# A change to a kernel

A Trainium2 kernel in raw Bass. Each change is traced through the code before it is run; then its result is given, and at the end why.

## The inputs

The reference program's inputs, by name, type and shape:

~~~text
L0_attn_x: float32 [4, 512, 128]
L0_attn_norm1_w: float32 [128]
L0_attn_norm2_w: float32 [128]
L0_attn_in_proj_w: float32 [640, 128]
L0_attn_out_proj_w: float32 [128, 128]
L0_attn_fc_w: float32 [512, 128]
L0_attn_proj_w: float32 [128, 512]
L0_ffn_w_up: float32 [512, 128]
L0_ffn_w_down: float32 [128, 512]
L1_attn_q_heads: float32 [128, 128]
L1_attn_k_heads: float32 [128, 128]
L1_attn_v_heads: float32 [128, 128]
L1_attn_output_proj: float32 [128, 128]
L1_ffn_router_w: float32 [128, 8]
L1_ffn_w1: float32 [8, 128, 512]
L1_ffn_b1: float32 [8, 512]
L1_ffn_w2: float32 [8, 512, 128]
L1_ffn_b2: float32 [8, 128]
L1_ffn_sw1: float32 [128, 512]
L1_ffn_sb1: float32 [512]
L1_ffn_sw2: float32 [512, 128]
L1_ffn_sb2: float32 [128]
L2_attn_W_qkv: float32 [128, 384]
L2_attn_b_qkv: float32 [384]
L2_attn_W_proj: float32 [128, 128]
L2_attn_b_proj: float32 [128]
L2_ffn_Win: float32 [128, 64]
L2_ffn_bin_: float32 [64]
L2_ffn_W1: float32 [64, 16]
L2_ffn_b1: float32 [64, 16]
L2_ffn_W2: float32 [64, 16]
L2_ffn_b2: float32 [64]
L2_ffn_Wout: float32 [64, 128]
L2_ffn_bout: float32 [128]
L3_attn_w_qkv: float32 [128, 384]
L3_attn_w_out: float32 [128, 128]
L3_attn_b_out: float32 [128]
L3_attn_void_q: float32 [1, 16, 1, 8]
L3_attn_void_k: float32 [1, 16, 1, 8]
L3_attn_void_v: float32 [1, 16, 1, 8]
L3_attn_attention_trace: float32 [16, 1, 1]
L3_attn_temperature_factor: float32 [16, 1, 1]
L3_ffn_ln_gamma: float32 [128]
L3_ffn_ln_beta: float32 [128]
L3_ffn_router_w: float32 [8, 128]
L3_ffn_gate_up_w: float32 [8, 512, 128]
L3_ffn_down_w: float32 [8, 128, 256]
~~~

## The kernel

This version passes the check below. Parts that the changes do not touch are left out, as marked.

~~~python
from contextlib import ExitStack
import numpy as np
import concourse.bass as bass
from concourse import mybir
F32 = mybir.dt.float32
BF16 = mybir.dt.bfloat16
U32 = mybir.dt.uint32
I32 = mybir.dt.int32
ALU = mybir.AluOpType
ACT = mybir.ActivationFunctionType
AX = mybir.AxisListType
P = 128
D = 128
B, S = 4, 512
NT = B * S // P
CT = S // P
H, HD = 16, 8
G, R = 4, 4
E = 8
SCAN = 64
CAP = 640
ROW = D + 1
NOWHERE = 4 * B * S
ET = CAP // P
HALF = CAP // 2
SLOTS = E * CAP
ROW3 = D + 2
PARTS3 = 2
TOKENS3 = B * S // PARTS3
TILES = 2 * NT // PARTS3 + E - 1
# ... lines 31 to 43 stand in the diff
GROUP1 = [range(0, 8), range(8, 12), range(12, 16)]
INSIDE1_SLOTS = {"tr": 39, "out": 41, "st": 42, "ln": 45, "r.tr": 47, "lg": 49}
GATE1_SLOTS = {82: 4, 84: 4, 85: 4, 86: 4, 87: 5, 89: 4, 90: 4, 91: 4, 115: 2, 117: 4, 118: 4, 119: 4, 120: 5, 122: 4, 123: 4, 124: 4}
EXP1_SLOTS, POS1_SLOTS, GATE1_FROM = {83: 0, 116: 1}, {89: 0, 122: 1}, {0: 0, 115: 1}
FIRST1_SLOTS = {**{93 + j: [j] for j in range(8)}, **{125 + j: [8 + j] for j in range(4)}}
SECOND1_SLOTS = {**{105 + j: [j] for j in range(8)}, 132: [8, 9], 133: [10, 11]}
# ... lines 50 to 61 stand in the diff
RES = float(1.0 / np.sqrt(2.0))
EPS32 = float(np.finfo(np.float32).eps)
NEG = -1.0e30
# ... lines 65 to 68 left out
NJ = 8
WHOLE = B
# ... lines 71 to 75 left out
def numbered(name, n):
    return " ".join(f"{name}{i}" for i in range(n))
# ... lines 78 to 82 left out
VECTOR_STEPS = words(" ".join([
    "m.ss m.xn m.cl m.cut m.heads m.cut0 m.pre m.inv m.u m.uu m.mem m.qn m.y0 m.y1 m.y2 m.y m.x1 m.ss2 m.xn2",
    "m.t m.tot", NORM_V.format("m"), "t.rcp t.xn t.ssp t.rcp2 t.tot", NORM_V.format("t"), PREP_V.format("p1"),
    "o1.tot", NORM_V.format("o1"), "r1.lg sh.t sh.y x0.y x0.y4 x1.y0 x1.y1 x1.y2 x1.y x1.y4",
    "cb.a cb.tot", NORM_V.format("cb"), PREP_V.format("p2"),
    "o2.tot", NORM_V.format("o2"), "ch.tot", NORM_V.format("ch"), PREP_V.format("p3"), "p3.vs",
    "o3.tot o3.bn o3.mv r3.lg o3.ln",
    "e.first e.tot", NORM_V.format("e")]))
# ... lines 91 to 100 stand in the diff
    "o2.tr o2.out ch.tr ch.s ch.out p3.tr p3.q p3.k p3.v p3.vs o3.tr o3.out r3.tr r3.lg"]))
PICK = "{0}max {0}eq {0}rank {0}best {0}pick"
CHOICES = ("{0}max {0}sub {0}sum {0}rcp {0}prob {0}amax {0}aeq {0}arank {0}abest {0}apick {0}not {0}rest {0}bmax {0}beq {0}brank {0}bbest {0}bpick "
           "{0}one {0}two {0}k1 {0}at1 {0}p2 {0}s2 {0}own1 {0}slot1 {0}to1 {0}k2 {0}at2 {0}own2 {0}slot2 {0}to2")
GATES = " ".join(["{0}max {0}sub {0}sum {0}eps {0}rcp {0}prob {0}clip", PICK.format("{0}a"), "{0}m1 {0}rest", PICK.format("{0}b"),
                  "{0}both {0}m2 {0}s0 {0}s1 {0}at{1} {0}o0 {0}o1 {0}d0 {0}d1 {0}to"])
TILE_STEPS = "{0}n {0}le {0}to {0}ge {0}e {0}expert {0}w {0}own {0}skip {0}at {0}row"
# ... lines 108 to 135 left out
    def __init__(self, sem, engine, chunk_steps, whole_steps, last_only=()):
# ... lines 137 to 140 left out
    def did(self, c, name):
        assert self.order[c][self.count[c]] == name, (c, name, self.order[c][self.count[c]])
        self.count[c] += 1
        return self.sems[c], 1
    def at(self, c, name):
        return self.sems[c], self.number[c][name]
def taken(steps, turns):
    at, ramp = [0] * B, -LEAD
# ... lines 149 to 157 left out
def build_program(nc, args, out):
    ctx = ExitStack()
    with ctx:
        def sb(name, shape, dt=F32):
            return ctx.enter_context(nc.sbuf_tensor(name, shape, dt))
        def sem(name):
            return ctx.enter_context(nc.semaphore(name))
        V = Steps(sem, "vector", VECTOR_STEPS, VECTOR_WHOLE, words("x1.y0 x1.y1 x1.y2"))
        A = Steps(sem, "scalar", SCALAR_STEPS, SCALAR_WHOLE)
        PO = Steps(sem, "gpsimd", GPSIMD_STEPS, GPSIMD_WHOLE)
        T = Steps(sem, "tensor", TENSOR_STEPS, TENSOR_WHOLE, words("o1.tr o1.out r1.tr r1.lg x1.o0 x1.o1 x1.o2 o3.tr o3.out r3.tr r3.lg"))
        vec, act, pool, pe, sp = nc.vector, nc.scalar, nc.gpsimd, nc.tensor, nc.sync
        LANE = 8192
        arena = sb("arena", [P, B * LANE])
        X = sb("X", [P, NT, ROW])
        VPAD = sb("VPAD", [P, UNITS * CT * R * 32])
        W0 = sb("W0", [P, 3584])
        PS = ctx.enter_context(nc.psum_tensor("PS", [P, 8, 512], F32))
        def view(base, at, shape, dt=F32, parts=P):
            n = int(np.prod(shape)) * (2 if dt == BF16 else 4) // 4
            v = base[0:parts, at:at + n]
            if dt == BF16:
                v = v.bitcast(BF16)
            names = " ".join("abcd"[:len(shape)])
            return v.rearrange(f"p ({names}) -> p {names}", **{"abcd"[i]: shape[i] for i in range(len(shape))})
        def flat(t):
            return t.rearrange("p a b -> p (a b)")
        def bank(i):
            return PS[:, i, :]
# ... lines 187 to 217 left out
        lanes = [Lane(c) for c in range(B)]
        slot_at = [lanes[s // 2].big + 2048 * (s % 2) for s in range(NB)]
        OQ = [view(arena, slot_at[s], [R, S], BF16) for s in range(NB)]
        OK = [view(arena, slot_at[s] + 1024, [R, S], BF16) for s in range(NB)]
        operands = [view(arena, lanes[c].big, [2, 2 * R * S], BF16) for c in range(2)]
        max_at = [lanes[0].big + 4096, lanes[1].big + 4096, 0, LANE]
        MQK = [view(arena, max_at[s], [2 * S], BF16) for s in range(NB)]
        MQ = [view(arena, max_at[s], [S], BF16) for s in range(NB)]
        MK = [view(arena, max_at[s] + 256, [S], BF16) for s in range(NB)]
        PB = view(arena, lanes[2].big, [2, R, S])
        VP = view(VPAD, 0, [UNITS, CT, R * 32]).rearrange("p u j (r d) -> p u j r d", r=R)
        W1E = view(VPAD, 0, [E, 512])
        W2E = view(VPAD, 4096, [E, 4, D])
# ... lines 231 to 243 stand in the diff
        X2 = [view(arena, 3 * LANE + 1024 + ROW * j if j < 3 else 3 * LANE, [ROW]) for j in range(CT)]
        s1w, s2w = view(arena, lanes[0].tail, [512]), view(arena, lanes[1].tail, [4, D])
        eb2 = [view(arena, lanes[2 + e // 4].tail + D * (e % 4), [D]) for e in range(E)]
        masks = ("causal_kq", "causal_qk", "alibi_kq", "alibi_qk", "tri")
        cst = {n: view(VPAD, 2048 + P * i, [P]) for i, n in enumerate(masks)}
        cst["ident"], cst["headmean"] = sb("c_ident", [P, P])[:], sb("c_headmean", [P, P])[:]
        bf = {n: sb("b_" + n, [P, P], BF16) for n in ("ident",) + masks}
        ident = cst["ident"]
# ... lines 252 to 276 left out
        rw3, lng = sb("rw3", [P, E]), sb("lng", [P, 2])
        steps3, upto, tile3 = sb("steps3", [P, 16]), sb("upto", [P, E, E]), sb("tile3", [P, 1 + PARTS3, TILES])
        base3, share3, place3 = sb("base3", [P, 2 * PARTS3, E]), sb("share3", [P, 2, NT]), sb("place3", [P, 2, NT])
        to3, name3 = sb("to3", [P, 2, NT], U32), sb("name3", [P, NBACK], U32)
        need, passed, weigh = sb("need", [P, E]), sb("passed", [P, E]), sb("weigh", [P, E])
        counts, expert, begin = sb("counts", [P, E, 16]), sb("expert", [P, TILES]), sb("begin", [P, TILES])
        ahead, own3 = sb("ahead", [P, TILES, E]), sb("own3", [P, TILES, E])
        expert_at, row_at = sb("expert_at", [P, PARTS3 * TILES], I32), sb("row_at", [P, PARTS3 * TILES], I32)
# ... lines 285 to 292 left out
        rows16 = nc.dram_tensor("rows16", (2, NLIN + 2, S), BF16, kind="Internal").ap()
        max_rows16 = nc.dram_tensor("max_rows16", (3, 8, S), BF16, kind="Internal").ap()
        out_tiles = out.rearrange("b (j p) d -> p (b j) d", p=P)
# ... lines 296 to 308 stand in the diff
        rows_in, blanked = [sem(f"rows_in{c}") for c in range(2)], [sem(f"blanked{c}") for c in range(2)]
        max_spilled, score_spilled = [sem(f"max_spilled{c}") for c in range(B)], [sem(f"score_spilled{c}") for c in range(B)]
        max_in = [sem(f"max_in{s}") for s in range(NB)]
        score_in = [sem(f"score_in{s}") for s in range(NB)]
        image_rows, blank_rows = sem("image_rows"), sem("blank_rows")
        max_row = [sem(f"max_row{s}") for s in range(NB)]
        ring_filled, ring_free, scored, exped = (sem(n) for n in ("ring_filled", "ring_free", "scored", "exped"))
        valued, evacuated, max_high, max_low, inverted = (
            sem(n) for n in ("valued", "evacuated", "max_high", "max_low", "inverted"))
        void_low, void_max, void_sum, void_exp, void_part, void_added = (
            sem(n) for n in ("void_low", "void_max", "void_sum", "void_exp", "void_part", "void_added"))
        token_in = sem("token_in")
        scattered, gathered = [sem(f"scattered{n}") for n in range(3)], [sem(f"gathered{c}") for c in range(B)]
        expert_x, returned, expert_w = [sem(f"expert_x{k}") for k in range(B)], [sem(f"returned{k}") for k in range(B)], sem("expert_w")
        out_done = sem("out_done")
# ... lines 324 to 345 left out
        ring_use, ring_freed, score_use = {}, [], {}
# ... lines 347 to 395 left out
        def sync_program():
            def load(s, dst, src):
                sp.dma_start(dst, src).then_inc(s, 16)
# ... lines 399 to 527 left out
            for c in range(B):
                sp.wait_ge(*T.at(c, "p1.tr"))
# ... lines 530 to 536 left out
            sp.wait_ge(valued, UNITS * CT)
            expert1_later_weights(1)
            for k in range(B):
                sp.wait_ge(returned[k], 16 * 2 * ET)
            for c in range(B):
                for n in range(2):
                    load(gathered[c], lanes[c].found[:, n], rows_y.rearrange("(n c j p) d -> n c p j d", n=2, c=B, p=P)[n, c])
# ... lines 544 to 549 stand in the diff
                    sp.wait_ge(returned3[i], 16 * (((part + 1) * TILES - 1 - i) // NBACK + 1))
                for c in range(part * B // PARTS3, (part + 1) * B // PARTS3):
                    for n in range(2):
                        load(found3[c], lanes[c].found[:, n], rows_y.rearrange("(n c j p) d -> n c p j d", n=2, c=B, p=P)[n, c])
            def store(c):
                sp.wait_ge(*V.at(c, "e.ln"))
                sp.dma_start(out_tiles[:, c * CT:(c + 1) * CT, :], lanes[c].X).then_inc(out_done, 16)
            def rows_behind(part, experts):
                sp.wait_ge(*V.at(WHOLE, f"t{part}.tail"))
                for e in experts:
                    at = nc.values_load(tail_at[0:1, part * E + e:part * E + e + 1], engines=[mybir.EngineType.SP], min_val=0, max_val=SLOTS3 - P,
                                        skip_runtime_bounds_check_because="a count is at most the tokens of the part")
                    load(zeroed3[part], slots3[bass.ds(at, P)], zeros[:])
            rows_behind(0, range(E))
            for t in range(ALL3):
# ... lines 565 to 567 left out
                if t % TILES == 0:
                    for g, tiles in enumerate(GROUP3):
                        if GROUP_PART[g] == part:
                            sp.wait_ge(scattered3[g], 16 * 2 * len(tiles))
# ... lines 572 to 578 stand in the diff
                load(tile_in[t % NTILE], x3[t % NTILE], slots3[bass.ds(at, P)])
                if t == 40:
                    rows_back(0)
# ... lines 582 to 586 left out
            sp.wait_ge(out_done, 16 * B)
        def tensor_program():
# ... lines 589 to 594 left out
            def token_major(c, b, lhs, rhs, nf, name):
                for j in range(CT):
                    for f in range(nf):
                        mm = pe.matmul(PS[:, b, j * D:(j + 1) * D], lhs(f, j), rhs(f), start=(f == 0), stop=(f == nf - 1))
# ... lines 599 to 622 left out
            def layer0(slot):
                pe.wait_ge(ident_in, 16)
                for step, c in taken(LAYER0_TENSOR, LAYER0_TENSOR_TURNS):
# ... lines 626 to 692 left out
                    elif step == "sum":
                        pe.wait_ge(*PO.at(c, "t.s1"))
                        for j in range(CT):
                            mm = pe.matmul(PS[:, L.B, j:j + 1], L.hsq[:, 0, j * P:(j + 1) * P], ones[:, 0:1], start=True, stop=True)
# ... lines 697 to 705 left out
            def attention(a):
# ... lines 707 to 721 left out
                def maxima(job):
# ... lines 723 to 729 left out
                    for i in range(2):
                        rows = slice(32 * (2 * rp + i), 32 * (2 * rp + i) + 32)
                        mm = pe.matmul(PS[:, b + i, 0:nk], MQ[s][rows, qt * P:(qt + 1) * P], MK[s][rows, 0:nk], start=True, stop=True)
                    if o["qk"]:
                        for i in range(2):
                            mm = pe.matmul(PS[:, b + i, qt * P:(qt + 1) * P], bf["ident"][:], bf[o["qk"]][:],
# ... lines 736 to 856 left out
            def out3(c, b, w):
                for j in range(CT):
                    mm = pe.matmul(PS[:, b, j * D:(j + 1) * D], lanes[c].xT[:, j * P:(j + 1) * P], w, start=True, stop=True)
                return mm
            def logits3(c, b, w):
                for j in range(CT):
                    mm = pe.matmul(PS[:, b, j * E:(j + 1) * E], lanes[c].xT[:, j * P:(j + 1) * P], w[:], start=True, stop=True)
# ... lines 864 to 928 left out
            def expert1_tile(e, j):
# ... lines 930 to 934 left out
                for f in range(4):
                    mm = pe.matmul(expert1_out(e, j), lanes[k].eh[:, f, j * P:(j + 1) * P], W2E[:, e, f, :], start=(f == 0), stop=(f == 3))
# ... lines 937 to 948 left out
            def void_scores(c):
                L = lanes[c]
                pe.wait_ge(*A.at(c, "p3.k"))
                for j in range(CT):
                    mm = pe.matmul(PS[:, L.A, j * H:(j + 1) * H], L.xT[:, j * P:(j + 1) * P], vkw[:], start=True, stop=True)
# ... lines 954 to 1002 left out
            def places3(g):
                tiles, first = GROUP3[g], GROUP_PART[g] * NT // 2
                n = len(tiles)
                pos = PS[:, counts_bank(g), 0:n * E + E].rearrange("p (j e) -> p j e", e=E)
                mm = pe.matmul(pos[:, 0:n], bf["tri"][:], M1b[:, tiles.start:tiles.stop], start=True, stop=True)
                for j in range(first, tiles.stop - 1):
                    i = max(j - tiles.start + 1, 0)
                    mm = pe.matmul(pos[:, i:n], onesb[:], M1b[:, j:j + 1].broadcast_to([P, n - i, E]),
                                   start=False, stop=True, skip_group_check=True)
                for j in range(first, tiles.stop if g != 1 else first):
                    mm = pe.matmul(pos[:, n], onesb[:], M1b[:, j], start=(j == first), stop=(j == tiles.stop - 1))
                return mm
            def last_chunk3(step):
                c, b = 3, lanes[3].A
                if step == "tr":
                    turn3(b, lanes[c].O).then_inc(*T.did(c, "o3.tr"))
                elif step == "out":
                    pe.wait_ge(*A.at(c, "o3.xT"))
                    out3(c, b, w3o).then_inc(*T.did(c, "o3.out"))
                elif step == "r.tr":
                    pe.wait_ge(*A.at(c, "r3.ln"))
                    turn3(b, lanes[c].rows[:, 0, :, 0:D]).then_inc(*T.did(c, "r3.tr"))
                elif step == "lg":
                    pe.wait_ge(*A.at(c, "r3.xT"))
                    logits3(c, b, rw3).then_inc(*T.did(c, "r3.lg"))
                elif step == "pos2":
# ... lines 1029 to 1073 stand in the diff
            layer0(attend[0])
            for t in rest(LAYER0_TENSOR_TURNS):
                attend[0](t)
# ... lines 1077 to 1086 left out
        def scalar_program():
# ... lines 1088 to 1103 left out
            def layer0():
# ... lines 1105 to 1108 left out
                for step, c in taken(LAYER0_SCALAR, LAYER0_SCALAR_TURNS):
                    L = lanes[c]
                    M = L.tmp
# ... lines 1112 to 1154 left out
            def attention(a):
                o = ATT[a]
                def exponentials(job):
# ... lines 1158 to 1162 left out
                    for i in range(2):
                        r, use = 2 * rp + i, score_use[a, job] + i
                        act.wait_ge(scored, use + 1)
                        act.activation(PB[:, kt % 2, r, q0:S], PS[:, 4 + use % 3, q0:S], ACT.Exp,
                                       scale=slope(u % G, r) if o["slope"] else 1.0).then_inc(exped, 1)
# ... lines 1168 to 1196 left out
            def exponential1(g):
                act.wait_ge(*V.at(WHOLE, f"q{g}.sub"))
                group = LG[:, GROUP1[g].start:GROUP1[g].stop]
                act.activation(group, group, ACT.Exp).then_inc(*A.did(WHOLE, f"q{g}.exp"))
            def inside3(t):
                step, c = inside(2, t)
                if step in ("tr", "r.tr"):
                    use = ring_use[2, step, c]
                    act.wait_ge(ring_filled, use + 1)
                    if step == "tr":
                        act.copy(lanes[c].xT, bank(2 * (use % 2))).then_inc(*A.did(c, "o3.xT"))
                    else:
# ... lines 1209 to 1216 stand in the diff
                L = lanes[c]
                act.wait_ge(*PO.at(c, "r3.nb"))
                act.wait_ge(*V.at(c, "o3.tot"))
                for j in range(CT):
                    t = act.activation(L.rows[:, 0, j, 0:D], L.tot[:, j, :], ACT.Identity, scale=L.rr[:, j:j + 1], bias=L.nb[:, j:j + 1])
                t.then_inc(*A.did(c, "r3.ln"))
# ... lines 1223 to 1289 left out
            def layer2():
                act.wait_ge(*V.at(WHOLE, "l2.w"))
                act.wait_ge(*V.at(WHOLE, "q3.q"))
                for step, c in taken(LAYER2_SCALAR, LAYER2_SCALAR_TURNS):
# ... lines 1294 to 1298 left out
                    elif step[0] == "h":
                        n = int(step[1])
                        activated(c, "ch.s", L.B, L.h8[:, n, :], ACT.Relu, f"ch.h{n}",
                                  scale=cw1[:, n:n + 1], bias=cb1[:, n:n + 1])
# ... lines 1303 to 1310 left out
            def exponential3(g):
                act.wait_ge(*V.at(WHOLE, f"g{g}.sub"))
                group = LG[:, GROUP3[g].start:GROUP3[g].stop]
                act.activation(group, group, ACT.Exp).then_inc(*A.did(WHOLE, f"g{g}.exp"))
            def last_chunk3(step):
                c, L = 3, lanes[3]
                if step == "xT":
# ... lines 1318 to 1345 stand in the diff
            experts1()
            combine_and_prep()
# ... lines 1348 to 1351 left out
        def vector_program():
# ... lines 1353 to 1356 left out
            def statistics(c, src, tag):
# ... lines 1358 to 1365 left out
            def normalised(c, src, dst, tag):
# ... lines 1367 to 1404 left out
            def layer0(slot):
                vec.wait_ge(*PO.at(WHOLE, "heads"))
                for step, c in taken(LAYER0_VECTOR, LAYER0_VECTOR_TURNS):
# ... lines 1408 to 1411 left out
                    M = L.tmp
                    first = M["heads"].rearrange("p (c s) -> p c s", s=SCAN)[:, :, 0:1]
# ... lines 1414 to 1425 left out
                        vec.tensor_scalar(M["clamped"], M["a"], 0.6, 0.9995, ALU.max, ALU.min).then_inc(*V.did(c, "m.cl"))
                        vec.wait_ge(*V.at(c, "m.cl"))
                        vec.tensor_copy(M["cut"], M["clamped"]).then_inc(*V.did(c, "m.cut"))
                        vec.tensor_copy(first, M["clamped"].rearrange("p (c s) -> p c s", s=SCAN)[:, :, 0:1]).then_inc(*V.did(c, "m.heads"))
# ... lines 1430 to 1649 left out
                vec.tensor_copy(M1b[:, own], m1).then_inc(*V.did(WHOLE, tag + "one"))
# ... lines 1651 to 1663 left out
                vec.tensor_copy(p2, second).then_inc(*V.did(WHOLE, tag + "p2"))
# ... lines 1665 to 1882 left out
                vec.tensor_tensor(M1b[:, j0:j0 + n], m1, m2, ALU.add).then_inc(*V.did(WHOLE, tag + "both"))
# ... lines 1884 to 1887 left out
                vec.tensor_reduce(share3[:, 0, j0:j0 + n], own3[:, 0:n], AX.X, ALU.add).then_inc(*V.did(WHOLE, tag + "s0"))
# ... lines 1889 to 1899 left out
                vec.tensor_tensor(rest2, pos, base3[:, part].unsqueeze(1).broadcast_to([P, n, E]), ALU.add).then_inc(*V.did(WHOLE, tag + "at"))
# ... lines 1901 to 1918 left out
                vec.tensor_copy(to3[:, :, j0:j0 + n], place3[:, :, j0:j0 + n]).then_inc(*V.did(WHOLE, tag + "to"))
                yield
            def tiles3(part):
                tag, own = f"t{part}.", slice(part * TILES, (part + 1) * TILES)
                every = [P, TILES, E]
# ... lines 1924 to 1930 left out
                vec.tensor_reduce(passed[:], ahead[:, 0:E], AX.X, ALU.add).then_inc(*V.did(WHOLE, tag + "to"))
                yield
                vec.wait_ge(*V.at(WHOLE, tag + "to"))
                vec.tensor_tensor(ahead[:], tile3[:, 0].unsqueeze(2).broadcast_to(every), passed[:].unsqueeze(1).broadcast_to(every), ALU.is_ge
                                  ).then_inc(*V.did(WHOLE, tag + "ge"))
                yield
                vec.wait_ge(*V.at(WHOLE, tag + "ge"))
# ... lines 1938 to 1944 stand in the diff
                vec.wait_ge(*V.at(WHOLE, tag + "w"))
                vec.tensor_tensor(own3[:], ahead[:], weigh[:].unsqueeze(1).broadcast_to(every), ALU.mult).then_inc(*V.did(WHOLE, tag + "own"))
                yield
                vec.wait_ge(*V.at(WHOLE, tag + "own"))
# ... lines 1949 to 1951 left out
                vec.tensor_tensor(begin[:], begin[:], tile3[:, 1 + part], ALU.add).then_inc(*V.did(WHOLE, tag + "at"))
                yield
                vec.wait_ge(*V.at(WHOLE, tag + "at"))
                vec.tensor_scalar(row_at[:, own], begin[:], float(SLOTS3 - P), None, ALU.min).then_inc(*V.did(WHOLE, tag + "row"))
# ... lines 1956 to 1971 left out
            def end_step(c, step):
                L = lanes[c]
                if step == "first":
                    vec.wait_ge(found3[c], 32)
                    vec.scalar_tensor_tensor(L.tot, L.X, 2.0, L.found[:, 0], ALU.mult, ALU.add).then_inc(*V.did(c, "e.first"))
                elif step == "tot":
                    vec.wait_ge(*V.at(c, "e.first"))
                    vec.tensor_tensor(L.tot, L.tot, L.found[:, 1], ALU.add).then_inc(*V.did(c, "e.tot"))
                elif step == "statistics":
                    vec.wait_ge(*V.at(c, "e.tot"))
                    statistics(c, L.tot, "e")
                else:
                    normalised(c, L.tot, L.X, "e")
            def experts3():
# ... lines 1986 to 2002 stand in the diff
                            vec.wait_ge(returned3[t % NBACK], 16 * (t // NBACK))
                        vec.wait_ge(summed3, t + 1)
                        vec.tensor_copy(y3[t % NBACK], PS[:, 7, t % 4 * D:t % 4 * D + D]).then_inc(stored3, 1)
                    if beat in TAIL_VECTOR:
                        last_chunk3(TAIL_VECTOR[beat])
                    g, steps = TAIL_GATES.get(beat, (0, 0))
                    for n in range(steps):
                        next(gates[g])
                    if beat in TAIL_NORMS:
                        c = TAIL_NORMS[beat]
                        normalised(c, lanes[c].tot, lanes[c].X, "o3")
                    if beat in END_BEATS:
# ... lines 2015 to 2041 left out
        def gpsimd_program():
# ... lines 2043 to 2148 left out
            def second_ids1(g):
                own = slice(GROUP1[g].start, GROUP1[g].stop)
                pool.wait_ge(scattered[g], 16 * len(GROUP1[g]))
                pool.tensor_copy(X[:, own, D], token_rows[:, 1, own]).then_inc(*PO.did(WHOLE, f"ids1_{g}"))
            def second1(j, row):
# ... lines 2154 to 2157 left out
                pool.indirect_dma_start(slots_x, bass.IndirectOffsetOnAxis(ap=scatter_to[:, 1, j:j + 1], axis=0),
                                        row, None, bounds_check=SLOTS - 1, oob_is_err=False).then_inc(scattered[g], 16)
# ... lines 2160 to 2198 left out
            def layer2(slot):
# ... lines 2200 to 2202 left out
                for step, c in taken(LAYER2_GPSIMD, LAYER2_GPSIMD_TURNS):
# ... lines 2204 to 2208 left out
                    elif step == "c.xb":
                        pool.wait_ge(*V.at(c, "o2.ln"))
# ... lines 2211 to 2214 left out
            def roots3(c):
                L = lanes[c]
                pool.wait_ge(*V.at(c, "o3.tot"))
                pool.tensor_copy(L.rows[:, :, :, D + 1], token_rows[:, :, c * CT:(c + 1) * CT]).then_inc(*PO.did(c, "r3.id"))
                pool.wait_ge(*V.at(c, "o3.mv"))
                pool.tensor_scalar(L.rr[:], L.mv[:, :, 1], 1.0 + 1e-5, 1e-10, ALU.mult, ALU.add).then_inc(*PO.did(c, "r3.lva"))
                pool.wait_ge(*PO.at(c, "r3.lva"))
                pool.tensor_tensor(L.rr[:], L.rr[:], mhalf[:, 0:CT], ALU.pow).then_inc(*PO.did(c, "r3.lrs"))
                pool.tensor_scalar(L.nb[:], L.mv[:, :, 0], -1.0, 0.0, ALU.mult, ALU.add).then_inc(*PO.did(c, "r3.nm"))
# ... lines 2224 to 2239 stand in the diff
            def inside3(t):
                step, c = inside(2, t)
                if t in BIAS_SLOTS:
                    pool.wait_ge(*V.at(BIAS_SLOTS[t], "p3.low"))
# ... lines 2244 to 2260 stand in the diff
                    norm(END_TILES[t], "e")
                pool.wait_ge(named3, t + 1)
                pool.wait_ge(stored3, t + 1)
# ... lines 2264 to 2285 stand in the diff
            def attention(a):
                o = ATT[a]
                def max_rows(u):
# ... lines 2289 to 2291 left out
                    else:
                        pool.wait_ge(*ring_freed[ring_use[a, "max", 8 * u + 7]])
                    if u > 0:
                        pool.wait_ge(ring_filled, ring_use[a, "turned", u - 1] + 1)
# ... lines 2296 to 2353 left out
def layout(x):
# ... lines 2355 to 2386 left out
    o["L3_attn_w_qkv"] = np.ascontiguousarray(np.concatenate([w[:, 0:D][:, perm], w[:, D:2 * D][:, perm], w[:, 2 * D:]], 1))
    o["L3_attn_w_out"], o["L3_attn_b_out"] = a["L3_attn_w_out"], a["L3_attn_b_out"]
    head = perm // HD
    o["L3_attn_trace_tf"] = np.ascontiguousarray(np.stack(
        [a["L3_attn_attention_trace"].reshape(H)[head], a["L3_attn_temperature_factor"].reshape(H)[head]], 1))
    o["L3_attn_void_k"] = np.ascontiguousarray(a["L3_attn_void_k"].reshape(D)[perm].reshape(D, 1))
# ... lines 2393 to 2398 stand in the diff
    i = np.arange(P)
    o["c_steps"] = np.tile(P * np.arange(16), (P, 1)).astype(f)
    o["c_upto"] = np.tile(np.tril(np.ones((E, E)))[None], (P, 1, 1)).astype(f)
    o["c_tiles"] = np.tile(np.stack([np.arange(TILES)] + [P * np.arange(TILES) + part * E * PLACES3 for part in range(PARTS3)])[None], (P, 1, 1)).astype(f)
# ... lines 2403 to 2422 left out
    for s in range(3):
        own, behind = pos // P == s, pos // P > s
# ... lines 2425 to 2430 left out
    for s in range(4):
        own, behind = pos // P == s, pos // P > s
# ... lines 2433 to 2442 left out
    arrays, args = {}, {}
    for name, a in layout(inputs).items():
        arrays["in_" + name] = a
        args[name] = nc.dram_tensor("in_" + name, a.shape, mybir.dt.from_np(a.dtype), kind="ExternalInput").ap()
# ... lines 2447 to 2450 left out
~~~

## The check

Each version is built for the chip and then run in the instruction-level simulator with its race detector on. The run must end, and the outputs must be finite and agree with the reference within bounds. A version can fail by a data race, a semaphore race, a deadlock, NaN or inf, wrong values, a read of memory that it has not written, or a refusal by the build. The simulator fills memory that was never written with NaN and refuses most reads of bytes that still belong to an earlier tile. The race detector takes semaphore waits and drains, with what follows from them, as order. Queue order serves between TensorE's matmuls and transposes, except in the row-tile case below; on another engine it does not order a compute instruction's write after an earlier compute instruction's read, whatever the distance. It also counts as data races, when nothing orders them, two engines on one PSUM bank and 32-partition quadrant, reads included; two matmuls from different row tiles of one tiling mode into one bank and quadrant; and two Pool instructions in which different Q7 cores both read or both write the same 16 partitions, the cores being counted from each operand's start partition. A wait on an engine's compute instruction covers its earlier compute instructions. Most reads of SBUF or PSUM bytes last written under another tensor's name are refused, padding included.

## Change 1, to the kernel above

~~~diff
--- before.py
+++ after.py
@@ -31,13 +31,13 @@
 PLACES3 = TOKENS3 + P
 SLOTS3 = PARTS3 * E * PLACES3 + P
 ALL3 = PARTS3 * TILES
-END_BEATS = {39: (0, "first"), 40: (0, "tot"), 41: (0, "statistics"), 43: (0, "normalised"),
+END_BEATS = {40: (0, "first"), 41: (0, "tot"), 42: (0, "statistics"), 43: (0, "normalised"),
              44: (1, "first"), 45: (1, "tot"), 46: (1, "statistics"), 48: (1, "normalised")}
 END_TILES = {39: 0, 44: 1}
 NTILE, NBACK = 8, 16
-AHEAD3 = 4
+WIDE3 = 6 * D
 INSIDE = 3
-INSIDE_SLOTS = {"tr": 39, "out": 41, "st": 42, "r.ln": 45, "r.tr": 47, "lg": 49, "row": 50}
+INSIDE_SLOTS = {"tr": 39, "out": 41, "st": 42, "r.ln": 45, "gb": 46, "r.tr": 47, "lg": 49}
 BIAS_SLOTS = {20: 0, 52: 1, 84: 2, 116: 3}
 GATE_SLOTS = {82: 2, 84: 4, 85: 4, 86: 4, 87: 4, 88: 5, 90: 3, 91: 4, 92: 4, 93: 4, 94: 4, 115: 2, 117: 4, 118: 4, 119: 4, 120: 4, 121: 5, 123: 1, 124: 5}
 POS_SLOTS, SHARE_SLOTS, EXP_SLOTS = {90: 0, 123: 1}, {92: 0, 124: 1}, {83: 0, 116: 1}
@@ -50,12 +50,13 @@
 IDS1_SLOTS = {104: 0, 131: 1}
 AFTER1_TENSOR = "3.tr 0.f01 3.out 1.f01 0.f2 0.f3 2.f01 3.r.tr 1.f2 1.f3 0.sum 3.lg 2.f2 2.f3 1.sum 3.pos 2.sum 3.f01 3.f2 3.f3 3.sum"
 AFTER1_SCALAR = "3.xT 0.h0 0.h1 1.h0 1.h1 0.h2 0.h3 2.h0 2.h1 3.r.xT 3.row 1.h2 1.h3 2.h2 3.exp 2.h3 3.h0 3.h1 3.h2 3.h3"
-TAIL_TENSOR = {0: "tr", 1: "out", 4: "r.tr", 5: "lg", 9: "pos2"}
-TAIL_SCALAR = {0: "xT", 3: "r.ln", 4: "r.xT", 6: "exp", 8: "row"}
-TAIL_VECTOR = {1: "tot", 5: "lg"}
-TAIL_NORMS = {14: 3, 15: 0, 17: 1, 19: 2}
-TAIL_GATES = {5: (2, 2), 6: (2, 6), 7: (2, 6), 8: (2, 6), 9: (2, 3), 10: (2, 8), 11: (2, 5), 12: (2, 6)}
+TAIL_TENSOR = {0: "tr", 1: "out", 5: "r.tr", 6: "lg", 10: "pos2"}
+TAIL_SCALAR = {0: "xT", 5: "r.ln", 6: "r.xT", 8: "exp"}
+TAIL_VECTOR = {1: "tot", 6: "lg"}
+TAIL_NORMS = {15: 3, 16: 0, 18: 1, 20: 2}
+TAIL_GATES = {6: (2, 2), 7: (2, 6), 8: (2, 6), 9: (2, 6), 10: (2, 3), 11: (2, 8), 12: (2, 5), 13: (2, 6)}
 TAIL_SCATTERS = {8: 2}
+TAIL_ROWS = 2
 GROUP3 = [range(0, 8), range(8, 12), range(12, 16)]
 GROUP_PART = [0, 1, 1]
 BEHIND_TILES = {20: range(0, 3), 21: range(3, 6), 22: range(6, 8)}
@@ -91,10 +92,10 @@
 SCALAR_STEPS = words(" ".join([
     "m.sq m.xT m.k m.a m.g m.v m.qq m.lnq m.rq m.sq2 m.xT2", numbered("m.h", 4), "t.xT", numbered("t.h", 4), "t.hh",
     "p1.xT p1.q p1.k o1.xT r1.xT", numbered("sh.h", 4), EXPERTS_A, "p2.xT p2.q p2.k",
-    "o2.xT ch.xT", numbered("ch.h", NJ), "p3.xT p3.q p3.k o3.xT r3.ln r3.xT r3.row"]))
+    "o2.xT ch.xT", numbered("ch.h", NJ), "p3.xT p3.q p3.k o3.xT r3.ln r3.xT"]))
 GPSIMD_STEPS = words(" ".join([
     "m.va m.rs m.va2 m.rs2 m.lva m.lrs t.va t.rt t.rs t.s2 t.s1 t.va2 t.rt2 t.rs2 t.lva t.lrs o1.lva o1.lrs",
-    "x0.id x1.id cb.lva cb.lrs o2.xb o2.lva o2.lrs ch.xb ch.lva ch.lrs o3.xb r3.id r3.lva r3.lrs r3.nm r3.nb o3.lva o3.lrs r3.sh e.lva e.lrs"]))
+    "x0.id x1.id cb.lva cb.lrs o2.xb o2.lva o2.lrs ch.xb ch.lva ch.lrs o3.xb r3.id r3.lva r3.lrs r3.nm r3.nb o3.lva o3.lrs r3.ga r3.be r3.s0 r3.sh e.lva e.lrs"]))
 TENSOR_STEPS = words(" ".join([
     "m.tr m.k m.a m.g m.v m.q m.hm m.out m.tr2", numbered("m.f", 4), "m.pr t.tr", numbered("t.u", 4), "t.dn t.sum",
     "p1.tr p1.q p1.k p1.v o1.tr o1.out r1.tr r1.lg", numbered("sh.f", 4), "sh.out", EXPERTS_T, "p2.tr p2.q p2.k p2.v",
@@ -231,13 +232,15 @@
         WE3 = view(VPAD, 0, [E * 768])
         x3 = [view(arena, lanes[3].big + 1024 + ROW3 * i, [ROW3]) for i in range(NTILE)]
         xT3 = [view(arena, lanes[0].tiles + ROW3 * NTILE + P * i, [P]) for i in range(4)]
-        gate3, h3 = ([view(arena, lanes[1].tiles + n + 256 * i, [256]) for i in range(4)] for n in (0, 1024))
+        gate3 = [view(arena, lanes[1].tiles + 256 * i, [256]) for i in range(4)]
+        wide3 = [view(arena, lanes[1].tiles + 1024 + 4 * P * i, [4 * P]) for i in range(3)]
         hT3 = [view(arena, lanes[2].tiles + 256 * i, [256]) for i in range(4)]
         y3 = [view(arena, lanes[3].big + 2304 + D * i, [D]) for i in range(NBACK)]
         w_in, w_out0, w_fc = view(W0, 0, [5 * D]), view(W0, 640, [D]), view(W0, 768, [512])
         w_pr, w_up, w_dn = view(W0, 1280, [4, D]), view(W0, 1792, [512]), view(W0, 2304, [4, D])
         win, wout2, wout, wout1 = view(W0, 0, [P]), view(W0, 128, [D]), view(W0, 1024, [NJ, D]), view(W0, 2048, [D], parts=64)
         w2qkv, w2p = view(W0, 2816, [3 * D]), view(W0, 3200, [D])
+        lnr = view(W0, 2816, [2, D])
         w3qkv, w3o = view(W0, 2176, [3 * D]), view(W0, 2560, [D])
         over_w, under_w = view(VPAD, 0, [2, 512]), view(VPAD, 1024, [2, 512])
         oT = view(arena, lanes[3].big + 512, [S])
@@ -296,13 +299,13 @@
         x_in = [sem(f"x_in{c}") for c in range(B)]
         const_in, ident_in, mask_in, win_in, fc_in = (sem(n) for n in ("const_in", "ident_in", "mask_in", "win_in", "fc_in"))
         l0_in, tern_in, l1_in, moe_in = (sem(n) for n in ("l0_in", "tern_in", "l1_in", "moe_in"))
-        l2_in, l2w_in, l3_in, l3w_in, ffn3_in, route3_in = (
-            sem(n) for n in ("l2_in", "l2w_in", "l3_in", "l3w_in", "ffn3_in", "route3_in"))
+        l2_in, l2w_in, l3_in, l3w_in, norm3_in, ffn3_in, route3_in = (
+            sem(n) for n in ("l2_in", "l2w_in", "l3_in", "l3w_in", "norm3_in", "ffn3_in", "route3_in"))
         zeroed3, scattered3 = [sem(f"zeroed3_{part}") for part in range(PARTS3)], [sem(f"scattered3_{g}") for g in range(3)]
         tile_in, returned3 = [sem(f"tile_in{i}") for i in range(NTILE)], [sem(f"returned3_{i}") for i in range(NBACK)]
-        turned3, multiplied3, back_turned3, summed3 = (sem(n) for n in ("turned3", "multiplied3", "back_turned3", "summed3"))
-        copied3, gated3, stored3, silu3, hidden3, named3 = (
-            sem(n) for n in ("copied3", "gated3", "stored3", "silu3", "hidden3", "named3"))
+        turned3, multiplied3, summed3 = (sem(n) for n in ("turned3", "multiplied3", "summed3"))
+        copied3, weights3, stored3, silu3, hidden3, named3 = (
+            sem(n) for n in ("copied3", "weights3", "stored3", "silu3", "hidden3", "named3"))
         found3 = [sem(f"found3_{c}") for c in range(B)]
         zeroed, cast16, shared_in, bias_in = (
             sem(n) for n in ("zeroed", "cast16", "shared_in", "bias_in"))
@@ -544,6 +547,9 @@
             spills_and_first_loads(1, "p2")
             attention(1)
             spills_and_first_loads(2, "p3")
+            for c in range(B):
+                sp.wait_ge(*T.at(c, "p2.v"))
+            load(norm3_in, lnr, args["L3_ffn_ln_rows"].unsqueeze(0).broadcast_to([P, 2, D]))
             attention(2)
             def rows_back(part):
                 for i in range(NBACK):
@@ -572,7 +578,7 @@
                     sp.wait_ge(zeroed3[part], 16 * (E + (part == 0)))
                     sp.wait_ge(*V.at(WHOLE, f"t{part}.row"))
                 if t >= NTILE:
-                    sp.wait_ge(hidden3, t - NTILE + 1)
+                    sp.wait_ge(turned3, t - NTILE + 1)
                     sp.wait_ge(named3, t - NTILE + 1)
                 at = nc.values_load(row_at[0:1, t:t + 1], engines=[mybir.EngineType.SP], min_val=0, max_val=SLOTS3 - P,
                                     skip_runtime_bounds_check_because="the row is clamped to the last tile of the table")
@@ -1029,45 +1035,40 @@
                     pe.wait_ge(*V.at(WHOLE, "g2.both"))
                     places3(2).then_inc(*T.did(WHOLE, "g2.pos"))
             def experts3():
-                def expert_of(t):
+                def weights_of(t):
                     if t % TILES == 0:
                         pe.wait_ge(*V.at(WHOLE, f"t{t // TILES}.row"))
-                    return nc.values_load(expert_at[0:1, t:t + 1], engines=[mybir.EngineType.PE], min_val=0, max_val=E - 1,
-                                          skip_runtime_bounds_check_because="the expert is clamped to the last one")
+                    at = nc.values_load(expert_at[0:1, t:t + 1], engines=[mybir.EngineType.PE], min_val=0, max_val=(E - 1) * WIDE3,
+                                        skip_runtime_bounds_check_because="the expert is clamped to the last one")
+                    return WE3[:, bass.ds(at, WIDE3)]
                 pe.wait_ge(ffn3_in, 16 * 2 * E)
                 pe.wait_ge(*ring_freed[-1])
-                experts = {0: expert_of(0)}
+                weights = {}
                 for beat in range(ALL3 + 3):
+                    if beat < ALL3:
+                        t = beat
+                        pe.wait_ge(tile_in[t % NTILE], 16 * (t // NTILE + 1))
+                        pe.transpose(PS[:, 2 * (t % 3), 0:P], x3[t % NTILE][:, 0:D], ident).then_inc(turned3, 1)
                     if 1 <= beat <= ALL3:
-                        t = beat - 1
+                        weights[beat - 1] = weights_of(beat - 1)
+                    if 2 <= beat < ALL3 + 2:
+                        t = beat - 2
                         if t >= 3:
                             pe.wait_ge(hidden3, t - 2)
+                        pe.wait_ge(weights3, t + 1)
                         pe.wait_ge(copied3, t + 1)
-                        pe.matmul(bank(2 * (t % 3) + 1), xT3[t % 4], WE3[:, bass.ds(experts[t] * 768, 512)], start=True, stop=True
-                                  ).then_inc(multiplied3, 1)
-                    if beat < ALL3:
-                        t = beat
-                        if t >= 3:
-                            pe.wait_ge(gated3, t - 2)
-                        pe.wait_ge(tile_in[t % NTILE], 16 * (t // NTILE + 1))
-                        pe.transpose(PS[:, 2 * (t % 3), 0:P], x3[t % NTILE][:, 0:D], ident).then_inc(turned3, 1)
-                        if t + 1 < ALL3:
-                            experts[t + 1] = expert_of(t + 1)
+                        for f in range(4):
+                            mm = pe.matmul(PS[:, 2 * (t % 3) + 1, f * P:(f + 1) * P], wide3[t % 3][:, f * P:(f + 1) * P], xT3[t % 4], start=True, stop=True)
+                        mm.then_inc(multiplied3, 1)
                     if beat >= 3:
                         t = beat - 3
-                        if t >= 1:
-                            pe.wait_ge(stored3, t)
-                        pe.wait_ge(gated3, t + 1)
+                        if t >= 4:
+                            pe.wait_ge(stored3, t - 3)
+                        pe.wait_ge(hidden3, t + 1)
                         for f in range(2):
                             mm = pe.matmul(PS[:, 7, t % 4 * D:t % 4 * D + D], hT3[t % 4][:, f * P:(f + 1) * P],
-                                           WE3[:, bass.ds(experts[t] * 768 + 512 + f * D, D)], start=(f == 0), stop=(f == 1))
+                                           weights[t][:, 4 * P + f * D:4 * P + (f + 1) * D], start=(f == 0), stop=(f == 1))
                         mm.then_inc(summed3, 1)
-                    if 2 <= beat < ALL3 + 2:
-                        t = beat - 2
-                        pe.wait_ge(hidden3, t + 1)
-                        for f in range(2):
-                            mm = pe.transpose(PS[:, 2 * (t % 3), P + f * P:2 * P + f * P], h3[t % 4][:, f * P:(f + 1) * P], ident)
-                        mm.then_inc(back_turned3, 1)
                     if beat in TAIL_TENSOR:
                         last_chunk3(TAIL_TENSOR[beat])
             attend = [attention(a) for a in range(3)]
@@ -1209,8 +1210,6 @@
                         act.activation(lanes[c].xT, bank(2 * (use % 2)), ACT.Identity, scale=lng[:, 0:1], bias=lng[:, 1:2]).then_inc(*A.did(c, "r3.xT"))
                 elif step == "r.ln":
                     row3(c)
-                elif step == "row":
-                    act.copy(lanes[c].rows[:, 1, :, 0:D], lanes[c].rows[:, 0, :, 0:D]).then_inc(*A.did(c, "r3.row"))
                 if t in EXP_SLOTS:
                     exponential3(EXP_SLOTS[t])
             def row3(c):
@@ -1318,28 +1317,31 @@
                     evacuate(c, "o3.tr", L.A, L.xT, "o3.xT")
                 elif step == "r.xT":
                     activated(c, "r3.tr", L.A, L.xT, ACT.Identity, "r3.xT", scale=lng[:, 0:1], bias=lng[:, 1:2])
-                elif step == "row":
-                    act.copy(L.rows[:, 1, :, 0:D], L.rows[:, 0, :, 0:D]).then_inc(*A.did(c, "r3.row"))
                 elif step == "r.ln":
                     row3(c)
                 else:
                     exponential3(2)
+            def wide_weights(t):
+                if t % TILES == 0:
+                    act.wait_ge(*V.at(WHOLE, f"t{t // TILES}.row"))
+                if t >= 3:
+                    act.wait_ge(multiplied3, t - 2)
+                at = nc.values_load(expert_at[0:1, t:t + 1], engines=[mybir.EngineType.Activation], min_val=0, max_val=(E - 1) * WIDE3,
+                                    skip_runtime_bounds_check_because="the expert is clamped to the last one")
+                act.copy(wide3[t % 3], WE3[:, bass.ds(at, 4 * P)]).then_inc(weights3, 1)
             def experts3():
-                for beat in range(ALL3 + 1):
+                act.wait_ge(ffn3_in, 16 * 2 * E)
+                for beat in range(ALL3 + 2):
                     if beat in TAIL_SCALAR:
                         last_chunk3(TAIL_SCALAR[beat])
-                    if beat < ALL3:
-                        t = beat
+                    if beat >= 2:
+                        t = beat - 2
                         if t >= 4:
                             act.wait_ge(hidden3, t - 3)
                         act.wait_ge(multiplied3, t + 1)
-                        act.activation(gate3[t % 4], PS[:, 2 * (t % 3) + 1, 0:256], ACT.Silu, scale=x3[t % NTILE][:, D:D + 1]).then_inc(silu3, 1)
-                    if beat >= 1:
-                        t = beat - 1
-                        if t >= 4:
-                            act.wait_ge(summed3, t - 3)
-                        act.wait_ge(back_turned3, t + 1)
-                        act.copy(hT3[t % 4], PS[:, 2 * (t % 3), P:3 * P]).then_inc(gated3, 1)
+                        act.activation(gate3[t % 4], PS[:, 2 * (t % 3) + 1, 0:256], ACT.Silu).then_inc(silu3, 1)
+                    if beat < ALL3:
+                        wide_weights(beat)
             layer0()
             attention(0)
             after_attention1()
@@ -1938,7 +1940,7 @@
                 vec.tensor_reduce(expert[:], ahead[:], AX.X, ALU.add).then_inc(*V.did(WHOLE, tag + "e"))
                 yield
                 vec.wait_ge(*V.at(WHOLE, tag + "e"))
-                vec.tensor_scalar(expert_at[:, own], expert[:], float(E - 1), None, ALU.min).then_inc(*V.did(WHOLE, tag + "expert"))
+                vec.tensor_scalar(expert_at[:, own], expert[:], float(E - 1), float(WIDE3), ALU.min, ALU.mult).then_inc(*V.did(WHOLE, tag + "expert"))
                 yield
                 vec.scalar_tensor_tensor(weigh[:], need[:], -float(P), base3[:, PARTS3 + part], ALU.mult, ALU.add).then_inc(*V.did(WHOLE, tag + "w"))
                 yield
@@ -1986,17 +1988,21 @@
                 for beat in range(ALL3 + 3):
                     if beat < ALL3:
                         t = beat
+                        i = t % NBACK
                         if t >= 4:
                             vec.wait_ge(multiplied3, t - 3)
                         vec.wait_ge(turned3, t + 1)
-                        vec.tensor_scalar(xT3[t % 4], PS[:, 2 * (t % 3), 0:P], lng[:, 0:1], lng[:, 1:2], ALU.mult, ALU.add).then_inc(copied3, 1)
-                    if 1 <= beat <= ALL3:
-                        t = beat - 1
+                        vec.tensor_copy(xT3[t % 4], PS[:, 2 * (t % 3), 0:P]).then_inc(copied3, 1)
+                        if t >= NBACK:
+                            vec.wait_ge(returned3[i], 16 * (t // NBACK))
+                        vec.wait_ge(tile_in[t % NTILE], 16 * (t // NTILE + 1))
+                        vec.tensor_scalar(name3[:, i:i + 1], x3[t % NTILE][:, D + 1:D + 2], 1.0, float(NOWHERE), ALU.mult, ALU.add).then_inc(named3, 1)
+                    if 2 <= beat < ALL3 + 2:
+                        t = beat - 2
                         if t >= 4:
-                            vec.wait_ge(back_turned3, t - 3)
+                            vec.wait_ge(summed3, t - 3)
                         vec.wait_ge(silu3, t + 1)
-                        vec.scalar_tensor_tensor(h3[t % 4], PS[:, 2 * (t % 3) + 1, 256:512], x3[t % NTILE][:, D:D + 1], gate3[t % 4], ALU.mult, ALU.mult
-                                                 ).then_inc(hidden3, 1)
+                        vec.tensor_tensor(hT3[t % 4], PS[:, 2 * (t % 3) + 1, 256:512], gate3[t % 4], ALU.mult).then_inc(hidden3, 1)
                     if beat >= 3:
                         t = beat - 3
                         if t >= NBACK:
@@ -2224,16 +2230,30 @@
                 pool.wait_ge(*PO.at(c, "r3.nm"))
                 pool.tensor_tensor(L.nb[:], L.nb[:], L.rr[:], ALU.mult).then_inc(*PO.did(c, "r3.nb"))
                 norm(c, "o3")
+            def scaled_rows3(c):
+                L = lanes[c]
+                pool.wait_ge(norm3_in, 16)
+                pool.wait_ge(*A.at(c, "r3.ln"))
+                pool.tensor_tensor(L.rows[:, 1, :, 0:D], L.rows[:, 0, :, 0:D], lnr[:, 0].unsqueeze(1).broadcast_to([P, CT, D]), ALU.mult
+                                   ).then_inc(*PO.did(c, "r3.ga"))
+                pool.wait_ge(*PO.at(c, "r3.ga"))
+                pool.tensor_tensor(L.rows[:, 1, :, 0:D], L.rows[:, 1, :, 0:D], lnr[:, 1].unsqueeze(1).broadcast_to([P, CT, D]), ALU.add
+                                   ).then_inc(*PO.did(c, "r3.be"))
             def shares3(g):
                 pool.wait_ge(*V.at(WHOLE, f"g{g}.s1"))
                 for c in range(GROUP3[g].start // CT, GROUP3[g].stop // CT):
-                    pool.tensor_copy(lanes[c].rows[:, :, :, D], share3[:, :, c * CT:(c + 1) * CT]).then_inc(*PO.did(c, "r3.sh"))
+                    rows, every = lanes[c].rows, [P, CT, D]
+                    own = [share3[:, n, c * CT:(c + 1) * CT].unsqueeze(2).broadcast_to(every) for n in range(2)]
+                    pool.wait_ge(*T.at(c, "r3.tr")) if c == B - 1 else pool.wait_ge(ring_filled, ring_use[2, "r.tr", c] + 1)
+                    pool.wait_ge(*PO.at(c, "r3.be"))
+                    pool.tensor_tensor(rows[:, 0, :, 0:D], rows[:, 1, :, 0:D], own[0], ALU.mult).then_inc(*PO.did(c, "r3.s0"))
+                    pool.wait_ge(*PO.at(c, "r3.s0"))
+                    pool.tensor_tensor(rows[:, 1, :, 0:D], rows[:, 1, :, 0:D], own[1], ALU.mult).then_inc(*PO.did(c, "r3.sh"))
             def scatter3(i):
                 j, n = i // 2, i % 2
                 c, g = j // CT, [j in tiles for tiles in GROUP3].index(True)
                 if i % (2 * CT) == 0:
                     pool.wait_ge(*PO.at(c, "r3.sh"))
-                    pool.wait_ge(*A.at(c, "r3.row"))
                     pool.wait_ge(*V.at(WHOLE, f"g{g}.to"))
                 pool.indirect_dma_start(slots3, bass.IndirectOffsetOnAxis(ap=to3[:, n, j:j + 1], axis=0), lanes[c].rows[:, n, j % CT, :], None,
                                         bounds_check=SLOTS3 - 1, oob_is_err=False).then_inc(scattered3[g], 16)
@@ -2244,17 +2264,13 @@
                     biased(BIAS_SLOTS[t], "o3", b3o)
                 if step == "st":
                     roots3(c)
+                elif step == "gb":
+                    scaled_rows3(c)
                 if t in SHARE_SLOTS:
                     shares3(SHARE_SLOTS[t])
                 for at, g in SHARE_SLOTS.items():
                     if 0 <= t - at - 1 < 2 * len(GROUP3[g]):
                         scatter3(2 * GROUP3[g].start + t - at - 1)
-            def name_of(t):
-                i = t % NBACK
-                if t >= NBACK:
-                    pool.wait_ge(returned3[i], 16 * (t // NBACK))
-                pool.wait_ge(tile_in[t % NTILE], 16 * (t // NTILE + 1))
-                pool.tensor_scalar(name3[:, i:i + 1], x3[t % NTILE][:, D + 1:D + 2], 1.0, float(NOWHERE), ALU.mult, ALU.add).then_inc(named3, 1)
             def row_back(t):
                 i = t % NBACK
                 if t in END_TILES:
@@ -2264,22 +2280,15 @@
                 pool.indirect_dma_start(rows_y, bass.IndirectOffsetOnAxis(ap=name3[:, i:i + 1], axis=0), y3[i], None,
                                         bounds_check=2 * B * S - 1, oob_is_err=False).then_inc(returned3[i], 16)
             def experts3():
-                for t in range(AHEAD3):
-                    name_of(t)
                 roots3(3)
-                named = AHEAD3
                 for t in range(ALL3):
+                    if t == TAIL_ROWS:
+                        scaled_rows3(3)
                     if t in TAIL_SCATTERS:
                         g = TAIL_SCATTERS[t]
                         shares3(g)
                         for i in range(2 * GROUP3[g].start, 2 * GROUP3[g].stop):
                             scatter3(i)
-                            if i % 2 and named < TILES:
-                                name_of(named)
-                                named += 1
-                    if named < (TILES if t < max(TAIL_SCATTERS) else ALL3) and named - t < NBACK - 1:
-                        name_of(named)
-                        named += 1
                     row_back(t)
                 for c in range(2, B):
                     norm(c, "e")
@@ -2393,6 +2402,7 @@
     o["L3_attn_void_v"] = a["L3_attn_void_v"].reshape(D)
     o["c_heads"] = np.ascontiguousarray((head[:, None] == np.arange(H)[None, :]).astype(f))
     o["L3_ffn_router_w"] = np.ascontiguousarray(a["L3_ffn_router_w"].T)
+    o["L3_ffn_ln_rows"] = np.ascontiguousarray(np.stack([a["L3_ffn_ln_gamma"], a["L3_ffn_ln_beta"]], 0))
     o["L3_ffn_ln"] = np.ascontiguousarray(np.stack([a["L3_ffn_ln_gamma"], a["L3_ffn_ln_beta"]], 1))
     o["L3_ffn_gate_up_w"] = np.ascontiguousarray(a["L3_ffn_gate_up_w"].transpose(0, 2, 1))
     o["L3_ffn_down_w"] = np.ascontiguousarray(a["L3_ffn_down_w"].transpose(0, 2, 1))
~~~

### Trace

1. Hunks in order.
- Constants: `END_BEATS`, the tail tables and `INSIDE_SLOTS` shift; `WIDE3` = 768; `TAIL_ROWS` = 2.
- Step lists: `r3.row` leaves ScalarE; `r3.ga r3.be r3.s0` join Pool.
- `h3` goes; `wide3` is three views of 512 at `lanes[1].tiles + 1024`.
- `lnr` views W0 at 2816 to 3072, over `w2qkv`.
- Semaphores: `norm3_in` and `weights3` come; `back_turned3` and `gated3` go.
- Sync: `lnr` is loaded after `p2.v`; the reload of `x3` waits on `turned3` instead of `hidden3`.
- TensorE `experts3`: transpose at beat t into bank 2(t%3), four matmuls at t+2 into bank 2(t%3)+1, output at t+3 into bank 7; the `stored3` wait becomes `t - 3` for t >= 4.
- ScalarE: the row copy goes; `wide_weights` is added; Silu loses its scale and runs at t+2.
- `expert_at` is multiplied by 768.
- VectorE: plain copy to `xT3`, takes over `name3`, writes `hT3` directly.
- Pool: `scaled_rows3` is new, `shares3` multiplies rows, `name_of` goes.
- Layout gains `L3_ffn_ln_rows`, shape [2, 128].

2. Sizes. NT = 16, TILES = 2·16/2 + 7 = 23, ALL3 = 46, so TensorE and VectorE run beats 0 to 48. TensorE order in beat b: transpose b, weights b-1, wide matmuls b-2, output b-3. VectorE order: copy b, name b, hidden b-2, store b-3.

3. `lnr` over `w2qkv`. Can the DMA overwrite weights still being read? The sync queue waits `T.at(c, "p2.v")` for all four lanes first. `p2.v` follows `p2.q p2.k` in the TensorE list, and a wait covers earlier instructions. `w2p` starts at 3200 and `w3o` ends at 2688, both outside 2816 to 3072. Pool reads after `pool.wait_ge(norm3_in, 16)`. Both views carry the name W0. Closed by those waits.

4. Even banks: transpose t against the copy of t-3. The wait `gated3 >= t - 2` is removed. Is bank 0 free at beat 3? At beat 2 TensorE executed `pe.wait_ge(copied3, 1)` for matmuls 0, and the transpose at beat 3 follows it. At beat 45 the previous beat waited `copied3 >= 43`, which covers tile 42. The ScalarE reader of these banks is gone. Ordered.

5. Odd banks. Matmuls t wait `hidden3 >= t - 2`, the VectorE read of tile t-3; that read waited `silu3`, so the ScalarE read of t-3 is covered as well. Silu reads columns 0:256 after `multiplied3 >= t + 1`; VectorE reads 256:512 only after `silu3 >= t + 1`, so the two never share the bank. The four matmuls each have `start=True, stop=True` on disjoint columns and none accumulates. Closed.

6. `wide3`, `gate3`, `xT3`, `hT3`. `wide_weights(3)` waits `multiplied3 >= 1`, the reader of `wide3[0]`. Matmuls wait `weights3 >= t + 1`. `xT3` is rewritten after `multiplied3 >= t - 3`, `gate3` after `hidden3 >= t - 3`, `hT3` after `summed3 >= t - 3`; each names tile t-4. `wide3` ends at `tiles + 2560` where `h3` ended at `tiles + 2048`; the `Lane` layout is left out, so the extra 512 words cannot be judged.

7. Offsets. The largest `expert_at` is 7·768 = 5376 and 5376 + 768 = 6144 = E·768, the end of `WE3`. The down slice 512 + f·128 matches the old offsets. ScalarE waits `ffn3_in` and `t{part}.row`, which follows `t{part}.expert` on VectorE. In bounds.

8. `x3` reload. Readers left are the transpose and the `name3` instruction; the sync queue waits `turned3` and `named3` for tile t-8. `name3[:, i]` is rewritten after `returned3[i]`. Column D of the rows is no longer written by `shares3`, yet the scatter reads `rows[:, n, j % CT, :]`; those arena bytes may hold earlier data, and the earlier writers are left out.

9. Bank 7. Before the change, `if t >= 1: pe.wait_ge(stored3, t)` held the output matmul t until the copy of tile t-1 had finished. Now it is `if t >= 4: pe.wait_ge(stored3, t - 3)`. That protects columns `t % 4 * D` against tile t-4 only. The reader is unchanged: `vec.tensor_copy(y3[t % NBACK], PS[:, 7, t % 4 * D:t % 4 * D + D])`, all 128 partitions. Does another wait order matmul t after copy t-1?

10. First trips. At beat 3 TensorE writes tile 0 to columns 0:128, `summed3` = 1. VectorE at beat 3 does copy 3, name 3, hidden 1 (`hidden3` = 2), then waits `summed3 >= 1` and reads bank 7 columns 0:128. TensorE at beat 4: the transpose waits on `tile_in`; matmuls 2 wait `weights3 >= 3` and `copied3 >= 3` (VectorE beat 2); output 1 has no `stored3` wait and waits `hidden3 >= 2`. That increment comes from the instruction before the store of tile 0. `weights3 >= 3` comes from ScalarE beat 2, whose waits reach `multiplied3 >= 1` and tail step `xT`, neither behind VectorE's store 0. So the write to columns 128:256 is unordered with the read of 0:128.

11. Reverse order? The store of tile 0 waits only `summed3 >= 1`, not 2, so it is not placed after matmul 1 either. Middle trip t = 20: `stored3 >= 17` covers tile 16, `hidden3 >= 21` comes at VectorE beat 22, covering stores through tile 18 (beat 21), while store 19 follows it. Last trip t = 45: `hidden3 >= 46` at beat 47 precedes store 44. The gap recurs on every trip. The Trainium skill, "PSUM — Partial Sum Buffer", states that two engines on one bank and quadrant collide even at disjoint columns, and the check counts such a pair as a data race.

12. Could a deadlock come earlier? Chunk 3: ScalarE `r.ln` at beat 5 needs Pool `roots3(3)`, which needs VectorE `tot` at beat 1, which follows TensorE `out` at beat 1. Pool at t = 2 waits `r3.ln`; it first needs `row_back(1)`, hence store 1 at VectorE beat 4, which needs Silu 2 at ScalarE beat 4. ScalarE beat 5 needs none of Pool's later work. No cycle. Pool at t = 8 waits `g2.s1`; VectorE reaches beat 13 without `returned3`, first needed at t = 16. `store(0)` and the body of `END_BEATS` are left out; beat 40 waits `found3[0]`, loaded after tile 40 and `returned3` for tiles up to 22. In any case these lie after beat 4.

13. Pool steps. Order is `r3.ga` (slot 46, after `r.ln` at 45), `r3.be`, `r3.s0`, `r3.sh`, matching the list. `r3.s0` overwrites row 0 after the transpose wait, and after `r3.be`, which covers the read in `r3.ga`. `r3.sh` waits `r3.s0`. Every operand is SBUF starting at partition 0, and each instruction waits on its predecessor. The maths holds: share times the normalised row enters both halves, as the two scales did before.

14. Weighing. The bank 7 conflict is certain on every schedule, since no wait chain links the store of tile t-1 with output matmul t, and it first arises at beat 4. The unseen `Lane` overlap and the unwritten column D are only possible, as is a build refusal of the register-offset operands. The forecast is a data race on PSUM bank 7 between TensorE's output matmul and VectorE's copy.

Verdict before the run: it fails with a data race (chance of passing: 5 in 100).

### Result

The version failed with a data race.

~~~text
PsumBankConflict: PSUM bank conflict (core 0): PE WRITE(PS) and the earlier DVE READ(PS) both use PSUM bank 7, partitions 0-31, and nothing orders them: the earlier instruction is DVE instruction #1375 and engine PE is only synchronized with DVE instructions through #1374.
Prior Instruction I-14802 : DVE TensorCopy wait:S[summed3]>=1 out=[dt.float32@arena_set+28928:[[32768, 128], [1, 128]]] in=[dt.float32@PS_set+3584:[[4096, 128], [1, 128]]]  update:S[stored3]++1
Current Instruction I-7842 :  PE Matmult out=[dt.float32@PS_set+3712:[[4096, 128], [1, 128]]] in=[dt.float32@VPAD_set:R[PE_tmp_7840][[8192, 128], [1, 128]], dt.float32@arena_set+19968:[[32768, 128], [1, 128]]] start_tensor_calc=True stop_tensor_calc=False tile_size=(128, 128) tile_position=(0, 0) 
~~~

## Trying a fix

Steps 9 to 11 found this fault. DVE #1375, waiting `summed3` >= 1, reads tile 0 at PS+3584; the PE write at PS+3712 is output matmul 1. PE knows DVE only through #1374. The relaxed `stored3` wait set it off; order per bank, not per column slice, is needed.

~~~diff
--- before.py
+++ after.py
@@ -1063,6 +1063,6 @@
                     if beat >= 3:
                         t = beat - 3
-                        if t >= 4:
-                            pe.wait_ge(stored3, t - 3)
+                        if t >= 1:
+                            pe.wait_ge(stored3, t)
                         pe.wait_ge(hidden3, t + 1)
                         for f in range(2):
~~~

Output matmul t now follows the copy of tile t-1, so bank 7 has one user at a time. TensorE at beat b waits for a store at VectorE beat b-1, whose `summed3` and Silu inputs come from TensorE beat b-1 or earlier, so no cycle forms. What the first fault may hide is the larger `wide3` area and column D, which is scattered but no longer written; both rest on left-out lines. Chance of passing: 77 in 100.

The patched version passed the check.

The run confirms the printed order: `pe.wait_ge(stored3, t)` for t >= 1 puts each output matmul behind the previous tile's bank 7 copy, and no second fault showed; the patched version was not run on a chip. The patch cures the fault and keeps the rest of the change. It gives up only the loosened wait. No other printed place needs mending.

## Why change 1 failed

The deciding rule comes from the message and from the Trainium skill, "PSUM — Partial Sum Buffer", which agree: two engines on one bank and quadrant must be ordered, even at disjoint columns. The kernel before the change writes and reads the same columns of bank 7, protected by `pe.wait_ge(stored3, t)`.

By that page a run on a chip would go wrong when the two accesses overlap, ending with status 1004 and mostly wrong reads; not run.

The trace in hindsight. Steps 9 to 11 decided it and named the reported pair.

Step 13 is false in "each instruction waits on its predecessor": `r3.ga` waits only on `norm3_in` and `r3.ln`, and in `shares3(0)` lane 1's `r3.s0` has no wait on lane 0's `r3.sh`. The patched version keeps those lines.

Steps 6, 8 and 12 rested on left-out lines, and "on every trip" in step 11 did not test the omitted sync lines. The trace named no second fault, and none showed. The patched version keeps `wide3` ending at `tiles + 2560`, the scatter of column D and the register-offset operands, which settles those doubts for this build and the simulator only.

To carry over. When a change loosens the wait on a ring of column slots inside one PSUM bank, check that each matmul into the bank is still ordered against the other engine's reads of every slot in the same bank and quadrant. A wait that covers only the same columns is not enough unless other waits order the rest, because the unit is bank and quadrant.
